# A change to a kernel

A Trainium2 kernel in raw Bass. Each change is traced through the code before it is run; then its result is given, and at the end why.

## The inputs

From the reference program:

~~~python
kernel_name = 'mk_seq_preln_d2_jaxref_r8_10a7f3'
~~~

The reference program's inputs, by name, type and shape:

~~~text
L0_attn_x: float32 [4, 512, 256]
L0_attn_Wq: float32 [256, 256]
L0_attn_Wk: float32 [256, 256]
L0_attn_Wv: float32 [256, 256]
L0_attn_Wo: float32 [256, 256]
L0_ffn_W_up: float32 [1024, 256]
L0_ffn_W_gate: float32 [1024, 256]
L0_ffn_W_down: float32 [256, 1024]
L1_attn_w_qkv: float32 [768, 256]
L1_attn_b_qkv: float32 [768]
L1_attn_w_out: float32 [256, 256]
L1_attn_b_out: float32 [256]
L1_ffn_gate_w: float32 [16, 256]
L1_ffn_gate_b: float32 [16]
L1_ffn_w1_shared: float32 [256, 176]
L1_ffn_w2_shared: float32 [176, 256]
L1_ffn_w3_shared: float32 [256, 176]
L1_ffn_w1_routed: float32 [16, 256, 176]
L1_ffn_w2_routed: float32 [16, 176, 256]
L1_ffn_w3_routed: float32 [16, 256, 176]
~~~

## The kernel

This version passes the check below. Parts that the changes do not touch are left out, as marked.

~~~python
from contextlib import ExitStack
import concourse.bass as bass
from concourse import mybir
ALU = mybir.AluOpType
ACT = mybir.ActivationFunctionType
F32 = mybir.dt.float32
F32R = mybir.dt.float32r
BF16 = mybir.dt.bfloat16
X = mybir.AxisListType.X
P = 128
D = 256
KH = D // P
B, T = 4, 512
TJ = T // P
NTOK = B * T
NH, HD = 16, 16
NP = NH // 2
HS = 64
Q_LO, K_LO, AUX = 16, 32, 48
FF = 1024
FM = FF // P
# ... lines 22 to 26 left out
GROUP = 16
NEG = -1.0e30
EPS = 1e-5
TEPS = 1e-8
# ... lines 31 to 38 stand in the diff
LAG = 2
T_BANK, PO_BANK = 6, 7
LOGIT_BANK = PO_BANK
TURN_AT = ((0, 0), (1, 1), (2, 1), (3, 1))
def attention_order():
    order = []
    for s in range(-1, NP + LAG + 1):
        done = s - LAG - 1
# ... lines 47 to 61 left out
        if 0 <= s - LAG < NP:
            order.append(("value", s - LAG, TJ - 1))
    return order
ORDER = attention_order()
UNITS = [x for x in ORDER if x[0] in ("score", "scoreT")]
# ... lines 67 to 72 stand in the diff
def unit_slot(unit):
    return UNITS.index(unit) % 3
def load_expert_step(sp, wstage, u, slot, w1, w3, w2, done):
    ats = [w1[:, bass.ts(u, PAIR)], w3[:, bass.ts(u, PAIR)], w2[bass.ts(u, PAIR), :]]
# ... lines 77 to 83 stand in the diff
        def sem(name):
            return ctx.enter_context(nc.semaphore(name))
        ps = ctx.enter_context(nc.psum_tensor("ps", [P, 8, 512], F32))
        wq0 = sb("wq0", [P, 2, KH, 3 * D], F32R)
        wo0s = sb("wo0s", [P, 2, KH, D], F32R)
# ... lines 89 to 91 left out
        tup = sb("tup", [P, KH, FF], F32R)
        tgate = sb("tgate", [P, KH, FF], F32R)
        tdown = sb("tdown", [P, FM, D], F32R)
# ... lines 95 to 98 left out
        thalf = sb("thalf", [P, 3])
        tnhalf = sb("tnhalf", [P, 3])
# ... lines 101 to 105 left out
        ident = sb("ident", [P, P])
# ... lines 107 to 109 left out
        epsc = sb("epsc", [P, TJ])
        halfc = sb("halfc", [P, TJ])
        xin = sb("xin", [P, TJ, D])
        xres = sb("xres", [P, TJ, D])
        xn = sb("xn", [P, TJ, D])
        xt = sb("xt", [P, 2, KH, T], F32R)
        xt0 = sb("xt0", [P, 2, KH, T], F32R)
# ... lines 117 to 125 left out
        mv = sb("mv", [P, 2, TJ, 2])
        vareps = sb("vareps", [P, 2, TJ])
        rstd = sb("rstd", [P, 2, TJ])
# ... lines 129 to 135 left out
        score = sb("score", [P, TJ, LOGIT_PAD])
# ... lines 137 to 146 left out
        qk1 = big[:, 0:4096].rearrange("p (l m t) -> p l m t", l=2, m=4)
        ptr = big[:, 4096:8192].rearrange("p (l m t) -> p l m t", l=2, m=TJ)
        q1 = qv[:, 0:2 * T].rearrange("p (a t) -> p a t", a=2)
        q2 = qv[:, 2 * T:4 * T].rearrange("p (a t) -> p a t", a=2)
        v1 = qv[:, :].rearrange("p (l j n) -> p l j n", l=2, j=TJ)
        gated = pt[:, 0]
        hid = pt[:, 1]
        p1 = pt[:, 0:2].rearrange("p a h t -> p (a h) t")
        w_loaded = [sem("w_loaded_even"), sem("w_loaded_odd")]
        bias_loaded = sem("bias_loaded")
        qkv0_split = sem("qkv0_split")
        split = sem("split")
# ... lines 159 to 165 stand in the diff
        x_loaded = sem("x_loaded")
        stats_done = [sem("stats0_done"), sem("stats_done")]
        aggr_done = [sem("aggr0_done"), sem("aggr_done")]
        vareps_done = [sem("vareps0_done"), sem("vareps_done")]
        rstd_done = [sem("rstd0_done"), sem("rstd_done")]
        xn_ready = [sem("xn0_ready"), sem("xn_ready")]
        xt0_psum = sem("xt0_psum")
        xt0_hi = sem("xt0_hi")
        xt0_lo = sem("xt0_lo")
        xt_psum = sem("xt_psum")
        xt_hi = sem("xt_hi")
        xt_lo = sem("xt_lo")
# ... lines 178 to 183 left out
        turn_read = sem("turn_read")
# ... lines 185 to 193 left out
        attn_psum = sem("attn_psum")
        x1_ready = sem("x1_ready")
# ... lines 196 to 201 left out
        x2_ready = sem("x2_ready")
# ... lines 203 to 218 left out
        bias_added = sem("bias_added")
# ... lines 220 to 226 stand in the diff
        probs_ready = sem("probs_ready")
        probt_psum = sem("probt_psum")
        probt_ready = sem("probt_ready")
        N_CONSTS = 12
# ... lines 231 to 233 left out
        UP, DOWN = 5, 7
        def staged(n):
            rows, cols = loads[n].shape
            c = rows // P
            return stage[:, n % 2, 0:c * cols].rearrange("p (c n) -> p c n", c=c)
# ... lines 239 to 241 left out
        def _(sp):
# ... lines 243 to 265 left out
            with sp.Fori(0, B - 1) as b:
                batch(b, True)
            batch(B - 1, False)
            sp.wait_ge(xt_psum, (B - 1) * 2 * NXT + 2 * XT_CTX + 2)
            load_expert_step(sp, wstage, 0, 0, w1, w3, w2, first_loaded)
# ... lines 271 to 279 stand in the diff
            pool.memset(mask_k[:], 0.0).then_inc(const_zero, 1)
            pool.memset(epsc[:], EPS).then_inc(consts, 1)
            pool.memset(halfc[:], -0.5).then_inc(consts, 1)
            pool.wait_ge(const_zero, 4)
            for m in (ident, identb):
                pool.affine_select(out=m[:], in_=m[:], compare_op=ALU.not_equal, fill=1.0, base=0,
                                   pattern=[[-1, P]], channel_multiplier=1).then_inc(consts, 1)
            pool.affine_select(out=mask_q[:], in_=mask_q[:], compare_op=ALU.is_ge, fill=NEG, base=0,
# ... lines 288 to 293 stand in the diff
            pool.memset(ka[P // 2:P, :, :].bitcast(F32), 0.0).then_inc(consts, 1)
            pool.wait_ge(consts, 9)
            pool.memset(kb[0:P // 2, :, :].bitcast(F32), 0.0).then_inc(consts, 1)
# ... lines 297 to 307 stand in the diff
                    loaded(pool, n)
# ... lines 309 to 315 stand in the diff
                    pool.wait_ge(scale_step, 4 * k + 1)
                    pool.tensor_scalar(tscale[:, k:k + 1], abstot[:, k:k + 1], 1.0 / (FF * D), TEPS,
                                       ALU.mult, ALU.add).then_inc(scale_step, 1)
                    pool.wait_ge(scale_step, 4 * k + 2)
                    pool.tensor_scalar(thalf[:, k:k + 1], tscale[:, k:k + 1], 0.5, 0.0,
                                       ALU.mult, ALU.add).then_inc(scale_step, 1)
# ... lines 322 to 344 stand in the diff
                pool.memset(qkt[:, :, NH:2 * NH, AUX:AUX + 2].bitcast(F32), 1.0).then_inc(pads_ready, 1)
                pool.memset(qkt[:, :, NH:2 * NH, AUX + 2:HS].bitcast(F32), 0.0).then_inc(pads_ready, 1)
            def rest(b, more):
                rstd_of(b * 3 + 1, 1)
# ... lines 349 to 357 left out
                pool.tensor_tensor(xres[:], xres[:], bo[:].rearrange("p (a n) -> p a n", a=1).to_broadcast([P, TJ, D]),
                                   ALU.add).then_inc(bias_added, 1)
                if more:
                    pool.wait_ge(xt_psum, b * 2 * NXT + 2 * XT_CTX + 2)
                    pool.tensor_tensor(pfence[:], epsc[:, 0:1], epsc[:, 0:1], ALU.add)
# ... lines 363 to 369 stand in the diff
                rest(b, True)
            rest(B - 1, False)
        @block.vector
# ... lines 373 to 388 stand in the diff
                if bias is None:
                    dve.tensor_tensor(xt[:, 1, kh], bank, xt[:, 0, kh].bitcast(F32), ALU.subtract)\
                        .then_inc(xt_lo, 1)
# ... lines 392 to 402 stand in the diff
                dve.tensor_tensor(qkt[:, j, 0:NH, Q_LO:Q_LO + HD], bank[:, 0:NH],
                                  qkt[:, j, 0:NH, 0:HD].bitcast(F32), ALU.subtract).then_inc(qk_lo, 1)
                dve.tensor_tensor(qkt[:, j, NH:2 * NH, K_LO:K_LO + HD], bank[:, NH:2 * NH],
                                  qkt[:, j, NH:2 * NH, 0:HD].bitcast(F32), ALU.subtract).then_inc(qk_lo, 1)
            def attention(b, first):
                for event in ORDER:
                    kind, p, u = event
                    if kind == "turn_k":
                        dve.wait_ge(turned, b * len(TURNS) + TURNS.index(event) + 1)
# ... lines 412 to 417 stand in the diff
                        dve.wait_ge(scored, b * 32 + n + 1)
                        dve.tensor_reduce(negm[:, p % 2, u], ps[:, 2 * s:2 * s + 2, 0:P * (u + 1)], X, ALU.max,
                                          negate=True).then_inc(max_done, 1)
                        if u == TJ - 1:
                            dve.wait_ge(max_done, b * 32 + n + 1)
                            aux = qkt[:, :, 2 * p:2 * p + 2, AUX]
                            dve.tensor_copy(aux, negm[:, p % 2]).then_inc(m_part, 1)
# ... lines 425 to 430 stand in the diff
                        g = p
                        dve.wait_ge(turned, b * len(TURNS) + TURNS.index(event) + 1)
# ... lines 433 to 435 left out
                        dve.tensor_tensor(xn[:, :, 4 * HD * g:4 * HD * (g + 1)].rearrange("p j (h c) -> p j h c", h=4),
# ... lines 437 to 449 stand in the diff
                    dve.wait_ge(up_psum, b * 2 * FM + 2 * m + 2)
# ... lines 451 to 453 left out
                    dve.tensor_tensor(hid[:, r], ps[:, 2 * r + 1], gated[:, r], ALU.mult).then_inc(hid_done, 1)
                    if more and m == LN0_AGGR - 1:
                        dve.wait_ge(x_loaded, b * 16 + 32)
# ... lines 457 to 463 stand in the diff
                    dve.wait_ge(down_psum, b * TJ + j + 1)
                    if j == 0:
# ... lines 466 to 471 stand in the diff
                    dve.scalar_tensor_tensor(qk1[:, 1, m], ps[:, m], bqk[:, m:m + 1], qk1[:, 0, m].bitcast(F32),
                                             ALU.add, ALU.subtract).then_inc(qk1_lo, 1)
# ... lines 474 to 497 left out
                for kh in range(KH):
                    low_half(b, XT_CTX, kh, bv[:, kh:kh + 1])
                for j in range(TJ):
                    dve.wait_ge(out1_psum, b * TJ + j + 1)
# ... lines 502 to 507 stand in the diff
                if part == 0:
                    dve.wait_ge(elog_done, b + 1)
                    dve.tensor_scalar(prob[:], elog[:], 1.0, None, ALU.add).then_inc(route, 1)
                    dve.wait_ge(route, at + 1)
                    dve.reciprocal(elog[:], prob[:]).then_inc(route, 1)
                elif part == 1:
                    dve.wait_ge(route, at + 2)
                    dve.tensor_tensor(s, elog[:], gb[:].rearrange("p (a e) -> p a e", a=1).to_broadcast(
                        [P, TJ, NE]), ALU.add).then_inc(route, 1)
                elif part == 2:
                    dve.wait_ge(route, at + 3)
                    dve.memset(fence[:], 0.0)
                    for j in range(TJ):
                        dve.max(top8[:, j], score[:, j]).then_inc(route, 1)
                elif part == 3:
                    dve.wait_ge(route, at + 3 + TJ)
                    dve.tensor_reduce(topsum[:], top8[:, :, 0:TOP_K], X, ALU.add).then_inc(route, 1)
                    dve.tensor_copy(top4[:, :, 0:TOP_K], top8[:, :, 0:TOP_K]).then_inc(route, 1)
                elif part == 4:
                    dve.wait_ge(route, at + 5 + TJ)
                    dve.reciprocal(topinv[:], topsum[:]).then_inc(route, 1)
                    for j in range(TJ):
                        dve.match_replace(others[:, j], top4[:, j], score[:, j], -3.0e38).then_inc(route, 1)
                elif part == 5:
                    dve.wait_ge(route, at + 6 + 2 * TJ)
                    dve.tensor_tensor(prob[:], others[:, :, 0:NE], s, ALU.not_equal).then_inc(route, 1)
                    dve.wait_ge(route, at + 7 + 2 * TJ)
                    dve.tensor_tensor(prob[:], prob[:], s, ALU.mult).then_inc(route, 1)
                else:
# ... lines 537 to 585 stand in the diff
            rest(B - 1, False)
            for part in range(ROUTER_PARTS):
                router(B - 1, part)
        @block.scalar
        def _(act):
            def high_half(b, t, kh, bias=None):
                bank = ps[:, XT_BANK[t] + kh]
                act.wait_ge(xt_psum, b * 2 * NXT + 2 * t + kh + 1)
                if bias is None:
# ... lines 595 to 604 stand in the diff
                    bank = ps[:, 2 * (j % 2)].rearrange("p (h a c) -> p h a c", h=2 * NH, a=1)
                    act.activation(qkt[:, j, 0:NH, 0:AUX].rearrange("p h (a c) -> p h a c", c=HD)[:, :, 0:3:2],
                                   bank[:, 0:NH].to_broadcast([P, NH, 2, HD]), ACT.Copy).then_inc(qk_hi, 1)
# ... lines 608 to 618 left out
            def attention(b, first):
                for event in ORDER:
                    kind, p, u = event
                    if kind in ("turn_k", "turn_q", "turn_shifted_q"):
# ... lines 623 to 633 left out
                                act.wait_ge(scored_t, b * 32 + TJ * (p - 1))
# ... lines 635 to 640 stand in the diff
                        w = T - P * u
# ... lines 642 to 646 left out
                    elif kind == "copy_out":
                        act.wait_ge(pv_done, b * 32 + 8 * (p + 1))
# ... lines 649 to 663 stand in the diff
                def high(m):
                    act.wait_ge(hid_done, b * FM + m + 1)
                    act.activation(hs[:, 0, m], hid[:, m % 2], ACT.Copy).then_inc(h_hi, 1)
# ... lines 667 to 675 left out
            def second_attention(b):
# ... lines 677 to 687 left out
                for i in range(TJ):
                    act.activation(ptr[:, 0, i], ps[:, 4 + i], ACT.Copy).then_inc(pt1_hi, 1)
# ... lines 690 to 707 stand in the diff
                act.wait_ge(logits_psum, b + 1)
                act.activation(elog[:], ps[:, LOGIT_BANK, 0:TJ * NE].rearrange("p (j e) -> p j e", j=TJ), ACT.Exp,
# ... lines 710 to 719 stand in the diff
            rest(B - 1, False)
            act.wait_ge(kept, 32 * B - 16)
# ... lines 722 to 736 stand in the diff
            def product(out, left, right, start=True, stop=True):
                terms = [(l, r, kh) for kh in range(KH) for l, r in ((0, 0), (1, 0), (0, 1))]
                for n, (l, r, kh) in enumerate(terms):
                    mm = pe.matmul(out, left(l, kh), right(r, kh), start=start and n == 0,
                                   stop=stop and n == len(terms) - 1)
                return mm
# ... lines 743 to 749 stand in the diff
                for j in range(TJ):
# ... lines 751 to 757 left out
                    product(ps[:, 2 * r + 1, 0:D], tokens, lambda part, kh: wq0[:, part, kh, 2 * D:3 * D])\
                        .then_inc(qkv_psum, 1)
            def turn_probs(b):
                pe.wait_ge(probs_ready, b + 1)
# ... lines 762 to 767 stand in the diff
                for event in ORDER:
                    kind, p, u = event
                    if kind.startswith("turn"):
                        n = TURNS.index(event)
# ... lines 772 to 810 left out
                    elif kind == "value":
# ... lines 812 to 818 left out
                        for h in range(2):
                            at = 32 * (2 * (p % 2) + h)
# ... lines 821 to 839 stand in the diff
                        for part in range(2):
                            mm = pe.matmul(ps[:, 4 + j, 0:D], hs[:, part, m, P * j:P * (j + 1)], tdown[:, m],
                                           start=m == 0 and part == 0, stop=m == FM - 1 and part == 1)
# ... lines 843 to 857 left out
            def second_attention(b, more):
# ... lines 859 to 878 left out
                for hh in range(KH):
                    for i in range(TJ):
                        if hh == 0:
                            pe.wait_ge(pt1_lo, b * TJ + i + 1)
                        for l, r in ((0, 0), (1, 0), (0, 1)):
                            mm = pe.matmul(ps[:, hh], v1[:, l, i, P * hh:P * (hh + 1)], ptr[:, r, i],
                                           start=i == 0 and l == 0 and r == 0, stop=i == TJ - 1 and r == 1)
                    mm.then_inc(xt_psum, 1)
                halves_ready(b, XT_CTX)
# ... lines 888 to 921 stand in the diff
        def sem(name):
            return ctx.enter_context(nc.semaphore(name))
        ps = ctx.enter_context(nc.psum_tensor("eps", [P, 8, 512], F32))
        routing = sb("routing", [P, 2, 2, NTOK])
        x3 = sb("x3", [P, NTOK // P, D])
        acc = sb("acc", [P, KH, NTOK])
        ident = sb("eident", [P, P])
# ... lines 929 to 951 left out
        acc_zeroed = sem("acc_zeroed")
# ... lines 953 to 966 left out
        def _(sp):
            def load_routing(u, slot):
                for s in range(2):
                    at = (2 * u + s - 2) * (P // GROUP)
                    rows = routing_d[bass.ds(at, P // GROUP), :].rearrange("(g a) n -> g a n", a=1)
                    sp.dma_start(routing[:, slot, s], rows.to_broadcast([P // GROUP, GROUP, NTOK]))\
                        .then_inc(routing_loaded[slot], 16)
            def load(u, slot):
# ... lines 975 to 980 stand in the diff
                load(2 * k, 0)
                load(2 * k + 1, 1)
            for c in range(B):
                sp.wait_ge(summed, c + 1)
# ... lines 985 to 988 left out
        def _(pool):
# ... lines 990 to 999 left out
            def step(u, slot):
                for n in range(NU):
                    pool.wait_ge(y_hi, NU * u + n + 1)
                    pool.tensor_tensor(ys[:, n % 4, 1], y[:, n % 2], ys[:, n % 4, 0].bitcast(F32), ALU.subtract)\
# ... lines 1004 to 1010 stand in the diff
# ... lines 1011 to 1043 left out
        def _(dve):
# ... lines 1045 to 1051 left out
            def step(u, slot, routed_round):
                shared = isinstance(u, int) and u == 0
                for n in range(NU):
# ... lines 1055 to 1069 left out
                    if n % 2 and not (shared and n == 1):
                        c = n // 2 - 1
                        if c < 0:
# ... lines 1073 to 1078 stand in the diff
                step(2 * k + 1, 1, k + 1)
                step(2 * k + 2, 0, k + 1)
            step(NPAIRS - 1, 1, LOOPS + 1)
            accumulate(B * NPAIRS - 1, B - 1)
# ... lines 1083 to 1090 left out
        def _(pe):
# ... lines 1092 to 1130 left out
            for c in range(B):
# ... lines 1132 to 1136 left out
                for j in range(TJ):
                    for half in range(KH):
                        at = D * (j % 2) + P * half
                        first = T * c + P * j
                        mm = pe.transpose(ps[:, 4 * (c % 2) + j // 2, at:at + P], acc[:, half, first:first + P],
                                          ident[:])
                mm.then_inc(acc_turned, 1)
def program(nc, t, out):
# ... lines 1145 to 1161 stand in the diff
    from concourse.bass_utils import run_bass_kernel_spmd as run
# ... lines 1163 to 1195 left out
~~~

## The check

Each version is built for the chip and then run in the instruction-level simulator with its race detector on. The run must end, and the outputs must be finite and agree with the reference within bounds. A version can fail by a data race, a semaphore race, a deadlock, NaN or inf, wrong values, a read of memory that it has not written, or a refusal by the build. The simulator fills memory that was never written with NaN and refuses most reads of bytes that still belong to an earlier tile.

## Change 1, to the kernel above

~~~diff
--- before.py
+++ after.py
@@ -31,8 +31,10 @@
 LOGIT_PAD = 20
 XT_Z, XT_LN1, XT_LN2, XT_CTX, XT_LN3 = range(5)
 NXT = 5
-XT_BANK = {XT_Z: 0, XT_LN1: 0, XT_LN2: 0, XT_CTX: 0, XT_LN3: 4}
+XT_BANK = {XT_Z: 2, XT_LN1: 0, XT_LN2: 0, XT_CTX: 0, XT_LN3: 4}
 XT0_BANK = 2
+WO_BANK = (4, 5, 0, 1)
+HALF = T // 2
 ROUTER_PARTS = 7
 ROUTER_PAIR = 1
 LN0_AGGR = 4
@@ -67,6 +69,12 @@
 TURNS = [x for x in ORDER if x[0].startswith("turn")]
 TURN_READS = {"turn_k": 2, "turn_q": 1, "turn_shifted_q": 1, "turn_out": 1}
 N_TURN_READS = sum(TURN_READS[k] for k, _, _ in TURNS)
+TERNARY_AT = ((4, 0), (5, 3), (7, 3))
+ABS_AT = (("scoreT", 0, 0), ("scoreT", 1, 0), ("scoreT", 3, 0))
+NORM3_AT = ORDER[0]
+LOGITS_AT = ("score", 0, 1)
+Z_AT = ("value", NP - 1, TJ - 2)
+assert NORM3_AT[0] == "turn_k"
 def turn_reads(event):
     n = TURNS.index(event)
     return sum(TURN_READS[k] for k, _, _ in TURNS[: n + 1])
@@ -77,7 +85,7 @@
     for k in range(3):
         sp.dma_start(wstage[:, slot, k], ats[k].rearrange("(c p) n -> p c n", p=P)).then_inc(done, 16)
 def layers(nc, x, wqkv0, wo0, w_up, w_gate, w_down, wqkv1, bqk1, bv1, wo1, bo1, gate_w, gate_b,
-           w1, w3, w2, x3_d, routing_d, stage, below, absout, xt4, big, wstage):
+           w1, w3, w2, x3_d, routing_d, stage, below, absout, xt4, big, wstage, kept):
     with ExitStack() as ctx:
         def sb(name, shape, dt=F32):
             return ctx.enter_context(nc.sbuf_tensor(name, shape, dt))
@@ -159,7 +167,7 @@
         split_end = sem("split_end")
         abs_summed = sem("abs_summed")
         scale_step = sem("scale_step")
-        tern_step = sem("tern_step")
+        below_done = sem("below_done")
         ternary = sem("ternary")
         const_zero = sem("const_zero")
         consts = sem("consts")
@@ -220,7 +228,6 @@
         x3_ready = sem("x3_ready")
         x3_stored = sem("x3_stored")
         first_loaded = sem("first_loaded")
-        kept = sem("kept")
         logits_psum = sem("logits_psum")
         elog_done = sem("elog_done")
         route = sem("route")
@@ -271,9 +278,17 @@
             load_expert_step(sp, wstage, 1, 1, w1, w3, w2, first_loaded)
             sp.wait_ge(first_loaded, 96)
             sp.wait_ge(x3_stored, 16 * B)
-            sp.wait_ge(kept, 32 * B)
         @block.gpsimd
         def _(pool):
+            def rstd_of(count, k):
+                for g in range(2):
+                    tiles = slice(2 * g, 2 * g + 2)
+                    pool.wait_ge(aggr_done[k], TJ * count - 2 + 2 * g)
+                    pool.tensor_tensor(vareps[:, k, tiles], mv[:, k, tiles, 1], epsc[:, tiles], ALU.add)\
+                        .then_inc(vareps_done[k], 1)
+                    pool.wait_ge(vareps_done[k], 2 * count - 1 + g)
+                    pool.tensor_tensor(rstd[:, k, tiles], vareps[:, k, tiles], halfc[:, tiles], ALU.pow)\
+                        .then_inc(rstd_done[k], 1)
             pool.memset(ident[:], 0.0).then_inc(const_zero, 1)
             pool.memset(identb[:], 0.0).then_inc(const_zero, 1)
             pool.memset(mask_q[:], 0.0).then_inc(const_zero, 1)
@@ -288,6 +303,8 @@
                                pattern=[[-1, P]], channel_multiplier=1).then_inc(consts, 1)
             pool.affine_select(out=mask_k[:], in_=mask_k[:], compare_op=ALU.is_ge, fill=NEG, base=0,
                                pattern=[[1, P]], channel_multiplier=-1).then_inc(consts, 1)
+            pool.wait_ge(consts, 2)
+            rstd_of(1, 0)
             pool.memset(vh[:, :, :, HD:HD + 1], 1.0).then_inc(consts, 1)
             pool.memset(vh[:, :, :, HD + 1:32], 0.0).then_inc(consts, 1)
             pool.wait_ge(consts, 8)
@@ -297,11 +314,6 @@
             pool.wait_ge(consts, 10)
             pool.memset(score[:, :, NE:LOGIT_PAD], NEG).then_inc(consts, 1)
             pool.memset(top4[:, :, TOP_K:8], NEG).then_inc(consts, 1)
-            def rstd_of(count, k):
-                pool.wait_ge(aggr_done[k], TJ * count)
-                pool.tensor_tensor(vareps[:, k], mv[:, k, :, 1], epsc[:], ALU.add).then_inc(vareps_done[k], 1)
-                pool.wait_ge(vareps_done[k], count)
-                pool.tensor_tensor(rstd[:, k], vareps[:, k], halfc[:], ALU.pow).then_inc(rstd_done[k], 1)
             def prepare_weights():
                 parts = {1: wo0s, 2: wq1, 3: wo1s, 4: gws}
                 for n, w in parts.items():
@@ -309,7 +321,7 @@
                     pool.tensor_copy(w[:, 0], staged(n)).then_inc(split, 1)
                     pool.wait_ge(split, n)
                     pool.tensor_tensor(w[:, 1], staged(n), w[:, 0].bitcast(F32), ALU.subtract).then_inc(split_end, 1)
-                for k, w in enumerate((tup, tgate, tdown)):
+                for k in range(3):
                     pool.wait_ge(abs_summed, k + 1)
                     pool.partition_all_reduce(abstot[:, k:k + 1], abssum[:, k:k + 1], P,
                                               bass.bass_isa.ReduceOp.add).then_inc(scale_step, 1)
@@ -322,23 +334,10 @@
                     pool.tensor_scalar(tnhalf[:, k:k + 1], tscale[:, k:k + 1], -0.5, 0.0,
                                        ALU.mult, ALU.add).then_inc(scale_step, 1)
                     pool.wait_ge(scale_step, 4 * k + 4)
-                    flat = w[:, :, :].rearrange("p c n -> p (c n)")
-                    for h in range(2):
-                        part = slice(1024 * h, 1024 * h + 1024)
-                        src = stage[:, (UP + k) % 2, part]
-                        steps = 5 * k + 3 * h
-                        pool.tensor_scalar(below[:], src, tnhalf[:, k:k + 1], 1.0, ALU.is_lt, ALU.mult)\
-                            .then_inc(tern_step, 1)
-                        pool.wait_ge(tern_step, steps + 1)
-                        pool.tensor_scalar(src, src, thalf[:, k:k + 1], 1.0, ALU.is_gt, ALU.mult)\
-                            .then_inc(tern_step, 1)
-                        pool.wait_ge(tern_step, steps + 2)
-                        pool.tensor_tensor(flat[:, part], src, below[:], ALU.subtract)\
-                            .then_inc(tern_step if h == 0 else split_end, 1)
-                        if h == 0:
-                            pool.wait_ge(tern_step, steps + 3)
-                        else:
-                            pool.wait_ge(split_end, 5 + k)
+                    if k == 2:
+                        pool.wait_ge(split_end, 5)
+                    pool.tensor_scalar(below[:, k % 2], stage[:, (UP + k) % 2], tnhalf[:, k:k + 1], 1.0,
+                                       ALU.is_lt, ALU.mult).then_inc(below_done, 1)
                 pool.tensor_tensor(tsgd[:], tscale[:, 1:2], tscale[:, 2:3], ALU.mult).then_inc(ternary, 1)
             def pads():
                 pool.memset(qkt[:, :, 0:NH, AUX:HS].bitcast(F32), 0.0).then_inc(pads_ready, 1)
@@ -363,7 +362,6 @@
                     pads()
                 rstd_of(b * 3 + 3, 1)
             pads()
-            rstd_of(1, 0)
             prepare_weights()
             pool.wait_ge(bias_loaded, 64)
             with pool.Fori(0, B - 1) as b:
@@ -373,16 +371,22 @@
         def _(dve):
             def statistics(k, j, src):
                 dve.bn_stats(stats[:, k, j], src[:, j]).then_inc(stats_done[k], 1)
-            def aggregate(count, k):
-                dve.wait_ge(stats_done[k], TJ * count)
+            def aggregate(count, k, g):
+                dve.wait_ge(stats_done[k], TJ * count - 2 + 2 * g)
                 dve.memset(fence[:], 0.0)
-                for j in range(TJ):
+                for j in (2 * g, 2 * g + 1):
                     dve.bn_aggr(mv[:, k, j], stats[:, k, j]).then_inc(aggr_done[k], 1)
             def normalised(count, k, src):
-                dve.wait_ge(rstd_done[k], count)
-                for j in range(TJ):
+                for j in range(TJ):
+                    if j % 2 == 0:
+                        dve.wait_ge(rstd_done[k], 2 * count - 1 + j // 2)
                     dve.tensor_scalar(xn[:, j], src[:, j], mv[:, k, j, 0:1], rstd[:, k, j:j + 1],
                                       ALU.subtract, ALU.mult).then_inc(xn_ready[k], 1)
+            def tile_statistics(b, n, j, ready):
+                dve.wait_ge(ready, b * TJ + j + 1)
+                statistics(1, j, xres)
+                if j % 2:
+                    aggregate(b * 3 + n, 1, j // 2)
             def low_half(b, t, kh, bias=None):
                 bank = ps[:, XT_BANK[t] + kh]
                 dve.wait_ge(xt_hi, b * 2 * NXT + 2 * t + kh + 1)
@@ -392,11 +396,17 @@
                 else:
                     dve.scalar_tensor_tensor(xt[:, 1, kh], bank, bias, xt[:, 0, kh].bitcast(F32),
                                              ALU.add, ALU.subtract).then_inc(xt_lo, 1)
+            def low_tokens(b, t, g):
+                at = slice(HALF * g, HALF * (g + 1))
+                dve.wait_ge(xt_hi, b * 2 * NXT + 2 * t + g + 1)
+                dve.tensor_tensor(xt[:, 1, :, at], ps[:, XT_BANK[t]:XT_BANK[t] + KH, at], xt[:, 0, :, at].bitcast(F32),
+                                  ALU.subtract).then_inc(xt_lo, 1)
             def low_halves0(b):
-                for kh in range(KH):
-                    dve.wait_ge(xt0_hi, b * 2 + kh + 1)
-                    dve.tensor_tensor(xt0[:, 1, kh], ps[:, XT0_BANK + kh], xt0[:, 0, kh].bitcast(F32), ALU.subtract)\
-                        .then_inc(xt0_lo, 1)
+                for g in range(2):
+                    at = slice(HALF * g, HALF * (g + 1))
+                    dve.wait_ge(xt0_hi, b * 2 + g + 1)
+                    dve.tensor_tensor(xt0[:, 1, :, at], ps[:, XT0_BANK:XT0_BANK + KH, at],
+                                      xt0[:, 0, :, at].bitcast(F32), ALU.subtract).then_inc(xt0_lo, 1)
             def low_heads(b, j):
                 dve.wait_ge(qk_hi, b * 8 + 2 * j + 2)
                 bank = ps[:, 2 * (j % 2)].rearrange("p (h c) -> p h c", h=2 * NH)
@@ -412,6 +422,8 @@
                         if p >= 4:
                             dve.wait_ge(scored_t, b * 32 + TJ * (p - 3))
                         dve.tensor_copy(kb[P // 2:P, p % 4], ps[P // 2:P, T_BANK]).then_inc(turn_read, 1)
+                        if event == NORM3_AT and not first:
+                            low_norm3(b - 1)
                     elif kind == "score":
                         n = TJ * p + u
                         s = unit_slot(event)
@@ -425,6 +437,13 @@
                             dve.wait_ge(m_part, b * NP + p + 1)
                             dve.tensor_tensor(qkt[:, :, 2 * p:2 * p + 2, AUX + 1], negm[:, p % 2],
                                               aux.bitcast(F32), ALU.subtract).then_inc(m_ready, 1)
+                        if first and (p, u) in TERNARY_AT:
+                            k = TERNARY_AT.index((p, u))
+                            w = (tup, tgate, tdown)[k]
+                            dve.wait_ge(below_done, k + 1)
+                            dve.scalar_tensor_tensor(w[:, :, :].rearrange("p c n -> p (c n)"), stage[:, (UP + k) % 2],
+                                                     thalf[:, k:k + 1], below[:, k % 2], ALU.is_gt, ALU.subtract)\
+                                .then_inc(split_end, 1)
                         if not first and p >= ROUTER_PAIR and TJ * (p - ROUTER_PAIR) + u < ROUTER_PARTS:
                             router(b - 1, TJ * (p - ROUTER_PAIR) + u)
                     elif kind == "turn_out":
@@ -437,13 +456,16 @@
                                           rows[:, :, :, 0:HD],
                                           zinv[:].rearrange("p j (h a) -> p j h a", a=1).to_broadcast([P, TJ, 4, HD]),
                                           ALU.mult).then_inc(turn_read, 1)
-                for kh in range(KH):
-                    low_half(b, XT_Z, kh)
+                    if event == Z_AT:
+                        low_half(b, XT_Z, 0)
+                low_half(b, XT_Z, 1)
                 if not first:
                     dve.wait_ge(x3_stored, b * 16)
                 for j in range(TJ):
                     dve.wait_ge(attn_psum, b * TJ + j + 1)
-                    dve.tensor_tensor(xres[:, j], ps[:, 2 + j, 0:D], xin[:, j], ALU.add).then_inc(x1_ready, 1)
+                    dve.tensor_tensor(xres[:, j], ps[:, WO_BANK[j], 0:D], xin[:, j], ALU.add).then_inc(x1_ready, 1)
+                    if j:
+                        tile_statistics(b, 1, j - 1, x1_ready)
             def feed_forward(b, more):
                 for m in range(FM):
                     r = m % 2
@@ -457,7 +479,8 @@
                         for j in range(TJ):
                             statistics(0, j, xin)
                     elif more and m == LN0_AGGR:
-                        aggregate(b + 2, 0)
+                        aggregate(b + 2, 0, 0)
+                        aggregate(b + 2, 0, 1)
                     elif more and m == LN0_AGGR + 2:
                         normalised(b + 2, 0, xin)
                 for j in range(TJ):
@@ -466,6 +489,8 @@
                         dve.wait_ge(ternary, 1)
                     dve.scalar_tensor_tensor(xres[:, j], ps[:, 4 + j, 0:D], tsgd[:, 0:1], xres[:, j],
                                              ALU.mult, ALU.add).then_inc(x2_ready, 1)
+                    if j:
+                        tile_statistics(b, 2, j - 1, x2_ready)
             def second_attention(b):
                 for m in range(4):
                     dve.wait_ge(qk1_hi, b * 4 + m + 1)
@@ -502,6 +527,11 @@
                     if j == 0:
                         dve.wait_ge(bias_added, b + 1)
                     dve.tensor_tensor(xres[:, j], ps[:, 4 + j, 0:D], xres[:, j], ALU.add).then_inc(x3_ready, 1)
+                    if j:
+                        tile_statistics(b, 3, j - 1, x3_ready)
+            def low_norm3(b):
+                for g in range(2):
+                    low_tokens(b, XT_LN3, g)
             def router(b, part):
                 at = b * N_ROUTE
                 s = score[:, :, 0:NE]
@@ -537,49 +567,41 @@
                     dve.wait_ge(route, at + 8 + 2 * TJ)
                     dve.tensor_tensor(probs[:], prob[:], topinv[:].rearrange(
                         "p (j a) -> p j a", a=1).to_broadcast([P, TJ, NE]), ALU.mult).then_inc(probs_ready, 1)
-            dve.wait_ge(qkv0_split, 1)
-            dve.tensor_tensor(wq0[:, 1], staged(0), wq0[:, 0].bitcast(F32), ALU.subtract).then_inc(qkv0_split, 1)
-            dve.wait_ge(bias_loaded, 64)
             def rest(b, more):
-                for j in range(TJ):
-                    dve.wait_ge(x1_ready, b * TJ + j + 1)
-                    statistics(1, j, xres)
-                aggregate(b * 3 + 1, 1)
+                tile_statistics(b, 1, TJ - 1, x1_ready)
                 normalised(b * 3 + 1, 1, xres)
-                for kh in range(KH):
-                    low_half(b, XT_LN1, kh)
+                for g in range(2):
+                    low_tokens(b, XT_LN1, g)
                 feed_forward(b, more)
-                for j in range(TJ):
-                    dve.wait_ge(x2_ready, b * TJ + j + 1)
-                    statistics(1, j, xres)
-                aggregate(b * 3 + 2, 1)
+                tile_statistics(b, 2, TJ - 1, x2_ready)
                 if more:
                     low_halves0(b + 1)
                 normalised(b * 3 + 2, 1, xres)
-                for kh in range(KH):
-                    low_half(b, XT_LN2, kh)
+                for g in range(2):
+                    low_tokens(b, XT_LN2, g)
                 second_attention(b)
-                for j in range(TJ):
-                    dve.wait_ge(x3_ready, b * TJ + j + 1)
-                    statistics(1, j, xres)
-                aggregate(b * 3 + 3, 1)
+                tile_statistics(b, 3, TJ - 1, x3_ready)
                 if more:
                     low_heads(b + 1, 0)
                 normalised(b * 3 + 3, 1, xres)
                 if more:
                     for j in range(1, TJ):
                         low_heads(b + 1, j)
-                for kh in range(KH):
-                    low_half(b, XT_LN3, kh)
+                else:
+                    low_norm3(b)
             dve.wait_ge(x_loaded, 16)
             for j in range(TJ):
                 statistics(0, j, xin)
-            aggregate(1, 0)
+                if j % 2:
+                    aggregate(1, 0, j // 2)
             normalised(1, 0, xin)
+            dve.wait_ge(qkv0_split, 1)
+            dve.tensor_tensor(wq0[:, 1], staged(0), wq0[:, 0].bitcast(F32), ALU.subtract).then_inc(qkv0_split, 1)
             low_halves0(0)
             for j in range(TJ):
                 low_heads(0, j)
             attention(0, True)
+            dve.wait_ge(bias_loaded, 64)
             with dve.Fori(0, B - 1) as b:
                 rest(b, True)
                 attention(b + 1, False)
@@ -595,10 +617,15 @@
                     act.activation(xt[:, 0, kh], bank, ACT.Copy).then_inc(xt_hi, 1)
                 else:
                     act.activation(xt[:, 0, kh], bank, ACT.Identity, bias=bias).then_inc(xt_hi, 1)
+            def high_tokens(b, t, g):
+                at = slice(HALF * g, HALF * (g + 1))
+                act.wait_ge(xt_psum, b * 2 * NXT + 2 * t + g + 1)
+                act.activation(xt[:, 0, :, at], ps[:, XT_BANK[t]:XT_BANK[t] + KH, at], ACT.Copy).then_inc(xt_hi, 1)
             def high_halves0(b):
-                for kh in range(KH):
-                    act.wait_ge(xt0_psum, b * 2 + kh + 1)
-                    act.activation(xt0[:, 0, kh], ps[:, XT0_BANK + kh], ACT.Copy).then_inc(xt0_hi, 1)
+                for g in range(2):
+                    at = slice(HALF * g, HALF * (g + 1))
+                    act.wait_ge(xt0_psum, b * 2 + g + 1)
+                    act.activation(xt0[:, 0, :, at], ps[:, XT0_BANK:XT0_BANK + KH, at], ACT.Copy).then_inc(xt0_hi, 1)
             def high_heads(b):
                 for j in range(TJ):
                     act.wait_ge(qkv_psum, b * TJ + j + 1)
@@ -635,6 +662,8 @@
                         act.wait_ge(turned, b * len(TURNS) + TURNS.index(event) + 1)
                         rows = P // 2 if kind == "turn_k" else P
                         act.activation(to, ps[0:rows, T_BANK], ACT.Copy).then_inc(turn_read, 1)
+                        if event == NORM3_AT and not first:
+                            high_norm3(b - 1)
                     elif kind == "scoreT":
                         n = TJ * p + u
                         s = unit_slot(event)
@@ -649,15 +678,18 @@
                         if p >= 2:
                             act.wait_ge(turned, b * len(TURNS) + TURNS.index(("turn_out", p - 2, 0)) + 1)
                         act.activation(ot[:, p % 2], ps[:, PO_BANK], ACT.Copy).then_inc(out_copied, 1)
-                    if first and event in (("scoreT", 1, 0), ("scoreT", 3, 0), ("scoreT", 5, 0)):
-                        k = p // 2
+                    if first and event in ABS_AT:
+                        k = ABS_AT.index(event)
                         loaded(act, UP + k)
                         act.activation(absout[:], stage[:, (UP + k) % 2, :], ACT.Abs,
                                        accum_out=abssum[:, k:k + 1]).then_inc(abs_summed, 1)
-                if not first:
-                    act.wait_ge(kept, b * 32 - 16)
-                for kh in range(KH):
-                    high_half(b, XT_Z, kh)
+                    if event == LOGITS_AT and not first:
+                        keep_norm3(b - 1)
+                    if event == Z_AT:
+                        if not first:
+                            act.wait_ge(kept, b * 32 - 16)
+                        high_half(b, XT_Z, 0)
+                high_half(b, XT_Z, 1)
                 if not first:
                     keep_routing(b - 1)
             def feed_forward(b):
@@ -690,18 +722,23 @@
                 for kh in range(KH):
                     high_half(b, XT_CTX, kh, bv[:, kh:kh + 1])
             def rest(b, more):
-                for kh in range(KH):
-                    high_half(b, XT_LN1, kh)
+                for g in range(2):
+                    high_tokens(b, XT_LN1, g)
                 feed_forward(b)
                 if more:
                     high_halves0(b + 1)
-                for kh in range(KH):
-                    high_half(b, XT_LN2, kh)
+                for g in range(2):
+                    high_tokens(b, XT_LN2, g)
                 second_attention(b)
                 if more:
                     high_heads(b + 1)
-                for kh in range(KH):
-                    high_half(b, XT_LN3, kh)
+                else:
+                    high_norm3(b)
+                    keep_norm3(b)
+            def high_norm3(b):
+                for g in range(2):
+                    high_tokens(b, XT_LN3, g)
+            def keep_norm3(b):
                 act.wait_ge(xt_lo, b * 2 * NXT + 2 * NXT)
                 act.dma_start(xt4[:, bass.ts(b, 2 * KH)].bitcast(F32), xt[:].rearrange("p l k t -> p (l k) t").bitcast(F32))\
                     .then_inc(kept, 16)
@@ -710,10 +747,10 @@
                                scale=-1.0).then_inc(elog_done, 1)
             loaded(act, 0)
             act.activation(wq0[:, 0], staged(0), ACT.Copy).then_inc(qkv0_split, 1)
-            act.wait_ge(bias_loaded, 64)
             high_halves0(0)
             high_heads(0)
             attention(0, True)
+            act.wait_ge(bias_loaded, 64)
             with act.Fori(0, B - 1) as b:
                 rest(b, True)
                 attention(b + 1, False)
@@ -722,15 +759,17 @@
             keep_routing(B - 1)
         @block.tensor
         def _(pe):
-            def turn_halves(bank, src, done, ready):
-                for kh in range(KH):
-                    for j in range(TJ):
-                        if kh == 0:
-                            ready(j)
-                        mm = pe.transpose(ps[:, bank + kh, P * j:P * (j + 1)], src[:, j, P * kh:P * (kh + 1)], ident[:])
-                    mm.then_inc(done, 1)
-            def turn_norm(b, t, n):
-                turn_halves(XT_BANK[t], xn, xt_psum, lambda j: pe.wait_ge(xn_ready[1], b * 12 + TJ * (n - 1) + j + 1))
+            def turn_half(bank, kh, src):
+                for j in range(TJ):
+                    mm = pe.transpose(ps[:, bank + kh, P * j:P * (j + 1)], src[:, j, P * kh:P * (kh + 1)], ident[:])
+                mm.then_inc(xt_psum, 1)
+            def turn_norm(bank, done, ready, count):
+                for j in range(TJ):
+                    pe.wait_ge(ready, count + j + 1)
+                    for kh in range(KH):
+                        mm = pe.transpose(ps[:, bank + kh, P * j:P * (j + 1)], xn[:, j, P * kh:P * (kh + 1)], ident[:])
+                    if j % 2:
+                        mm.then_inc(done, 1)
             def halves_ready(b, t):
                 for kh in range(KH):
                     pe.wait_ge(xt_lo, b * 2 * NXT + 2 * t + kh + 1)
@@ -743,7 +782,7 @@
             def x_tile(j):
                 return lambda part, kh: xt[:, part, kh, P * j:P * (j + 1)]
             def turn_norm0(b):
-                turn_halves(XT0_BANK, xn, xt0_psum, lambda j: pe.wait_ge(xn_ready[0], b * TJ + j + 1))
+                turn_norm(XT0_BANK, xt0_psum, xn_ready[0], b * TJ)
             def project(b):
                 for kh in range(KH):
                     pe.wait_ge(xt0_lo, b * 2 + kh + 1)
@@ -762,6 +801,8 @@
                 for j in range(TJ):
                     mm = pe.transpose(ps[0:NE, T_BANK, P * j:P * (j + 1)], probs[:, j], ident[:])
                 mm.then_inc(probt_psum, 1)
+            def turn_norm3(b):
+                turn_norm(XT_BANK[XT_LN3], xt_psum, xn_ready[1], b * 12 + 2 * TJ)
             def attention(b, first):
                 pe.wait_ge(qk_lo, b * 8 + 8)
                 pe.wait_ge(pads_ready, b * 3 + 3)
@@ -821,19 +862,31 @@
                             mm = pe.matmul(ps[at:at + 32, PO_BANK, P * u:T], vh[:, u, 2 * p + h],
                                            pt[:, n % 3, h, 0:w], start=u == 0, stop=u == TJ - 1)
                         mm.then_inc(pv_done, 1)
-                turn_halves(XT_BANK[XT_Z], xn, xt_psum,
-                            lambda j: pe.wait_ge(turn_read, b * N_TURN_READS + N_TURN_READS))
+                    if not first and event == NORM3_AT:
+                        turn_norm3(b - 1)
+                    if not first and event == LOGITS_AT:
+                        logits(b - 1)
+                    if event == Z_AT:
+                        pe.wait_ge(turn_read, b * N_TURN_READS + turn_reads(("turn_out", 1, 0)))
+                        turn_half(XT_BANK[XT_Z], 0, xn)
+                pe.wait_ge(turn_read, b * N_TURN_READS + N_TURN_READS)
+                turn_half(XT_BANK[XT_Z], 1, xn)
                 if not first:
                     turn_probs(b - 1)
-                halves_ready(b, XT_Z)
                 pe.wait_ge(split_end, 1)
-                for j in range(TJ):
-                    product(ps[:, 2 + j, 0:D], x_tile(j), lambda part, kh: wo0s[:, part, kh]).then_inc(attn_psum, 1)
+                for kh in range(KH):
+                    pe.wait_ge(xt_lo, b * 2 * NXT + 2 * XT_Z + kh + 1)
+                    for j in range(TJ):
+                        for l, r in ((0, 0), (1, 0), (0, 1)):
+                            mm = pe.matmul(ps[:, WO_BANK[j], 0:D], x_tile(j)(l, kh), wo0s[:, r, kh],
+                                           start=kh == 0 and l == 0 and r == 0, stop=kh == 1 and r == 1)
+                        if kh == 1:
+                            mm.then_inc(attn_psum, 1)
                 if not first:
                     pe.wait_ge(probt_ready, b)
             def feed_forward(b):
                 halves_ready(b, XT_LN1)
-                pe.wait_ge(ternary, 1)
+                pe.wait_ge(split_end, 7)
                 def down(m):
                     pe.wait_ge(h_lo, b * FM + m + 1)
                     for j in range(TJ):
@@ -888,34 +941,36 @@
                 pe.wait_ge(split_end, 3)
                 for j in range(TJ):
                     product(ps[:, 4 + j, 0:D], x_tile(j), lambda part, kh: wo1s[:, part, kh]).then_inc(out1_psum, 1)
-            def router(b):
+            def logits(b):
                 halves_ready(b, XT_LN3)
                 pe.wait_ge(split_end, 4)
                 for j in range(TJ):
                     mm = product(ps[:, LOGIT_BANK, NE * j:NE * (j + 1)], x_tile(j), lambda part, kh: gws[:, part, kh])
                 mm.then_inc(logits_psum, 1)
             def rest(b, more):
-                turn_norm(b, XT_LN1, 1)
+                turn_norm(XT_BANK[XT_LN1], xt_psum, xn_ready[1], b * 12 + 0)
                 feed_forward(b)
                 if more:
                     turn_norm0(b + 1)
-                turn_norm(b, XT_LN2, 2)
+                turn_norm(XT_BANK[XT_LN2], xt_psum, xn_ready[1], b * 12 + 4)
                 second_attention(b, more)
                 if more:
                     project(b + 1)
-                turn_norm(b, XT_LN3, 3)
-                router(b)
-            pe.wait_ge(consts, N_CONSTS)
+                else:
+                    turn_norm3(b)
+                    logits(b)
+            pe.wait_ge(consts, 4)
             turn_norm0(0)
             pe.wait_ge(qkv0_split, 2)
             project(0)
+            pe.wait_ge(consts, N_CONSTS)
             attention(0, True)
             with pe.Fori(0, B - 1) as b:
                 rest(b, True)
                 attention(b + 1, False)
             rest(B - 1, False)
             turn_probs(B - 1)
-def experts(nc, w1, w3, w2, x3_d, routing_d, xt4, wstage, out):
+def experts(nc, w1, w3, w2, x3_d, routing_d, xt4, wstage, kept, out):
     with ExitStack() as ctx:
         def sb(name, shape, dt=F32):
             return ctx.enter_context(nc.sbuf_tensor(name, shape, dt))
@@ -975,6 +1030,7 @@
                 sp.wait_ge(y_ready, NU * (u - 1))
                 load_expert_step(sp, wstage, u, slot, w1, w3, w2, w_loaded[slot])
                 load_routing(u, slot)
+            sp.wait_ge(kept, 32 * B)
             load_routing(1, 1)
             sp.dma_start(x3[:], x3_d.rearrange("(j p) n -> p j n", p=P)).then_inc(x3_loaded, 16)
             with sp.Fori(1, LOOPS + 1) as k:
@@ -1004,7 +1060,6 @@
                         .then_inc(y_lo, 1)
                     if n == 3 and not (isinstance(u, int) and u == NPAIRS - 1):
                         split_low(u + 1, 1 - slot)
-            pool.memset(acc[:], 0.0).then_inc(acc_zeroed, 1)
             split_low(0, 0)
             steps(pool, step)
         @block.scalar
@@ -1073,6 +1128,7 @@
                             accumulate(B * u - 1, B - 1)
                         else:
                             accumulate(B * u + c, c)
+            dve.memset(acc[:], 0.0).then_inc(acc_zeroed, 1)
             dve.wait_ge(acc_zeroed, 1)
             step(0, 0, None)
             with dve.Fori(0, LOOPS) as k:
@@ -1145,17 +1201,18 @@
     x3_d = nc.dram_tensor("x3_kept", [NTOK, D], F32).ap()
     routing_d = nc.dram_tensor("routing_kept", [HID // GROUP, NTOK], F32).ap()
     with ExitStack() as ctx:
-        with nc.sbuf_tensor("stage", [P, 2, 2048], F32) as stage, nc.sbuf_tensor("below", [P, 1024], F32) as below, \
+        with nc.sbuf_tensor("stage", [P, 2, 2048], F32) as stage, nc.sbuf_tensor("below", [P, 2, 2048], BF16) as below, \
                 nc.sbuf_tensor("absout", [P, 2048], BF16) as absout:
             pass
         xt4 = ctx.enter_context(nc.sbuf_tensor("xt4", [P, B * 2 * KH, T], F32R))
         with nc.sbuf_tensor("wstage", [P, 2, 3, 2, PAIR], F32) as wstage:
             pass
         big = ctx.enter_context(nc.sbuf_tensor("big", [P, 8192], F32R))
+        kept = ctx.enter_context(nc.semaphore("kept"))
         layers(nc, t["x"], t["wqkv0"], t["wo0"], t["w_up"], t["w_gate"], t["w_down"], t["wqkv1"], t["bqk1"], t["bv1"],
                t["wo1"], t["bo1"], t["gate_w"], t["gate_b"], t["w1"], t["w3"], t["w2"], x3_d, routing_d,
-               stage, below, absout, xt4, big, wstage)
-        experts(nc, t["w1"], t["w3"], t["w2"], x3_d, routing_d, xt4, wstage, out)
+               stage, below, absout, xt4, big, wstage, kept)
+        experts(nc, t["w1"], t["w3"], t["w2"], x3_d, routing_d, xt4, wstage, kept, out)
 def kernel(**inputs):
     import numpy as np
     import concourse.bacc as bacc
~~~

### Trace

1. The diff, hunk by hunk.
- Constants: `XT_Z` moves to banks 2,3. `WO_BANK = (4, 5, 0, 1)`, `HALF = 256`.
- New events `TERNARY_AT`, `ABS_AT`, `NORM3_AT`, `LOGITS_AT`, `Z_AT = ("value", 7, 2)`.
- `kept` is now created in `program`. `tern_step` becomes `below_done`. The SP wait on `kept` moves into `experts`.
- Pool: `rstd_of` works in two halves and its first call moves up among the constants. The ternary loop shrinks to one `is_lt` per k into `below[:, k % 2]`.
- DVE: statistics per tile pair, `low_tokens` over token halves of two banks, the ternary step inside `attention`, `low_norm3` at `NORM3_AT`, later `qkv0_split` and `bias_loaded` waits.
- ACT: `high_tokens`, `high_norm3`, `keep_norm3`, new `ABS_AT`, Z halves split around `Z_AT`.
- PE: `turn_norm` loops j outside kh, `turn_norm3` and `logits` move into the next `attention`, the `wo0s` product runs kh-outer, `ternary` wait becomes `split_end >= 7`, `consts >= 4` at the start.
- Experts: `acc` memset moves from Pool to DVE. `below` becomes [P, 2, 2048] bf16.

2. `rstd_of`. For count 1, g=0 waits `aggr_done >= 2`, then `vareps_done >= 1`; g=1 waits 4 and 2. `aggregate` gives two increments per g, and `normalised` waits `rstd_done` 1 at j=0 and 2 at j=2. For count 12 the values are 46, 48 and 23, 24. `tile_statistics(b, n, 1)` waits `stats_done >= 4*count - 2`, exactly the statistics issued so far. These counts agree.

3. `consts`. `epsc` and `halfc` give 1 and 2; four `affine_select` follow with 3 to 6; then `pool.wait_ge(consts, 2)`. Is 2 met only by the two memsets? `pool.wait_ge(const_zero, 4)` stands between them and the selects, but it names `const_zero`, not `consts`. On PE, `pe.wait_ge(consts, 4)` must cover `ident` (the third increment) while the fifth and sixth follow with no wait between. All twelve increments come from Pool alone. The Trainium skill, page "GPSIMD Engine Reference", states that each Q7 core is strict in its own share and that an instruction completes when all eight cores are done, but it warns that consecutive instructions are no barrier between cores. Each core finishes N before N+1, so the counts 2 and 4 name the first two and first four instructions. A semaphore race is not shown here.

4. `xt_psum` order. Per batch: Z gives 1,2; LN1 3,4; LN2 5,6; CTX 7,8; LN3 9,10. `turn_norm3(b - 1)` sits at `ORDER[0]` of `attention(b)`, before `Z_AT`, so for b=1 the values 9,10 precede 11,12. `xn_ready[1]` base `b*12 + 8` matches the old `TJ*(3-1)`. ACT and DVE keep the same order for `xt_hi` and `xt_lo`.

5. The rewritten `turn_norm`, first trip, `turn_norm0(0)`, banks 2 and 3. j=0 writes columns 0:128 of both banks, j=1 columns 128:256, then `xt0_psum` becomes 1. j=2 waits only `xn_ready[0] >= 3` and writes columns 256:384 of banks 2 and 3; j=3 writes 384:512 and `xt0_psum` becomes 2.
ACT: `act.wait_ge(xt0_psum, b * 2 + g + 1)` with g=0 passes at 1 and reads `ps[:, 2:4, 0:256]` on all 128 partitions. DVE: `dve.wait_ge(xt0_hi, 1)` then reads the same region.

6. Does anything keep the PE writes of j=2,3 apart from the ACT read of g=0? The only wait inside the loop is `pe.wait_ge(ready, count + j + 1)`, fed by DVE `normalised`, which waits on `rstd_done` and knows nothing of `xt0_hi`. ACT g=0 waits only for the j=1 transpose. So ACT reads banks 2,3 while PE may write banks 2,3, in other columns. In the old code the increment came after all four tiles of bank `bank + kh`, and PE then moved to the other bank. The Trainium skill, page "PSUM — Partial Sum Buffer", states that two engines on one bank and quadrant collide even at disjoint columns, and that guards must be by bank and quadrant, not address. This is a bank conflict with no order.

7. A second pair in the same banks. ACT g=1 waits `xt0_psum >= 2` and reads `ps[:, 2:4, 256:512]`. DVE g=0 waits `xt0_hi >= 1` and reads `ps[:, 2:4, 0:256]`. ACT g=1 has no wait on `xt0_lo`. The same page counts a ScalarE read against a VectorE read as a collision. In the old code ACT read bank 3 while DVE read bank 2. The pattern repeats for LN1 and LN2 in banks 0,1 and LN3 in banks 4,5, for b=0 to 3.

8. LN3 in banks 4,5 inside `attention`. `unit_slot` gives s=2 for `UNITS[2]`, which writes `ps[:, 4:6]`. That score must follow `low_norm3`. `logits` waits `halves_ready(b, XT_LN3)` at ("score", 0, 1). The order of `UNITS` and the PE score lines are left out, so this is not decided.

9. Z in banks 2,3 at ("value", 7, 2). Slot 1 occupies banks 2,3, and the last scoreT units may still use it. The deciding lines of `ORDER` and the PE waits are left out. The wait for ("turn_out", 1, 0) covers `xn` columns 0:128, since each g writes 64 columns.

10. The `wo0s` product. Groups j=0..3 use banks 4,5,0,1, one open group per bank, `start` at kh=0 and `stop` at kh=1, r=1. They avoid banks 2,3, which DVE still reads for Z half 1. DVE reads `WO_BANK[j]` after `attn_psum`.

11. Ternary. Pool gives `split_end` 1 to 4; DVE gives 5, 6, 7. Can DVE's increment mix with Pool's? The last Pool subtract has no printed Pool wait on `split_end >= 4` before `below_done`; `loaded` is left out, so that link is open. `below[:, 0]` is reused at k=2 after `split_end >= 5`, the DVE read for k=0. PE waits 7 before `tup`, `tgate`, `tdown`. Values 0 and 1 are exact in bf16; both DVE inputs are SBUF from partition 0. `tsgd` stays guarded by `dve.wait_ge(ternary, 1)`.

12. `keep_norm3(b - 1)` reads `xt` by DMA after `xt_lo >= 10b`. The overwrite at `Z_AT` waits `kept >= 32b - 16`: for b=1, 16, that DMA. `logits` reads `xt` on PE before `turn_half`, whose increment ACT awaits. In `experts`, `sp.wait_ge(kept, 128)` precedes `load_routing`. Whether PE's reads of `xt4` are covered lies in omitted lines, though `act.wait_ge(kept, 32 * B - 16)` remains. The DVE memset of `acc` is followed by its own `acc_zeroed` wait. `below` grows from 4096 to 8192 bytes; the total cannot be formed.

13. Weighing. The counts close and no wait cycle appears in the printed lines. The conflict of steps 6 and 7 is unordered on every schedule and arises in the first `turn_norm0(0)`, ahead of the open points in steps 8, 9 and 11. The bytes are disjoint, so a detector that went by address alone would miss it, but the check names bank conflicts. The forecast is a data race on PSUM banks 2 and 3.

Verdict before the run: it fails with a data race (chance of passing: 22 in 100).

### Result

The version failed with a data race.

~~~text
PsumBankConflict: PSUM bank conflict (core 0): Activation READ(ps) and the earlier PE WRITE(ps) both use PSUM bank 2, partitions 0-31, and nothing orders them: the earlier instruction is PE instruction #5 and engine Activation is only synchronized with PE instructions through #4.
Prior Instruction I-2278 :  PE Matmult wait:S[xn0_ready]>=3 out=[dt.float32@ps_set+1280:[[4096, 128], [1, 128]]] in=[dt.float32@ident_set:[[128, 128], [1, 128]], dt.float32@xn_set+512:[[1024, 128], [1, 128]]] start_tensor_calc=True stop_tensor_calc=True is_transpose=True tile_size=(128, 128) tile_position=(0, 0) 
Current Instruction I-1467 : ACT Activation wait:S[xt0_psum]>=1 out=[dt.float32r@xt0_set:[[2048, 128], [512, 2], [1, 256]]] in=[dt.float32@ps_set+1024:[[4096, 128], [512, 2], [1, 256]], 0, 1, 0] func=ActivationFunctionType.Copy  update:S[xt0_hi]++1
~~~

## Trying a fix

Steps 5 and 6 found it: I-2278 (PE #5, `ps_set+1280`, `xn0_ready` 3) is the j=2, kh=0 transpose into bank 2. I-1467 reads that bank from 1024 after `xt0_psum` 1, covering only PE #4. Repair: one bank per token half, in all five places.

~~~diff
--- before.py
+++ after.py
@@ -400,5 +400,6 @@
                 at = slice(HALF * g, HALF * (g + 1))
                 dve.wait_ge(xt_hi, b * 2 * NXT + 2 * t + g + 1)
-                dve.tensor_tensor(xt[:, 1, :, at], ps[:, XT_BANK[t]:XT_BANK[t] + KH, at], xt[:, 0, :, at].bitcast(F32),
+                bank = ps[:, XT_BANK[t] + g].rearrange("p (k t) -> p k t", k=KH)
+                dve.tensor_tensor(xt[:, 1, :, at], bank, xt[:, 0, :, at].bitcast(F32),
                                   ALU.subtract).then_inc(xt_lo, 1)
             def low_halves0(b):
@@ -406,5 +407,6 @@
                     at = slice(HALF * g, HALF * (g + 1))
                     dve.wait_ge(xt0_hi, b * 2 + g + 1)
-                    dve.tensor_tensor(xt0[:, 1, :, at], ps[:, XT0_BANK:XT0_BANK + KH, at],
+                    bank = ps[:, XT0_BANK + g].rearrange("p (k t) -> p k t", k=KH)
+                    dve.tensor_tensor(xt0[:, 1, :, at], bank,
                                       xt0[:, 0, :, at].bitcast(F32), ALU.subtract).then_inc(xt0_lo, 1)
             def low_heads(b, j):
@@ -621,10 +623,12 @@
                 at = slice(HALF * g, HALF * (g + 1))
                 act.wait_ge(xt_psum, b * 2 * NXT + 2 * t + g + 1)
-                act.activation(xt[:, 0, :, at], ps[:, XT_BANK[t]:XT_BANK[t] + KH, at], ACT.Copy).then_inc(xt_hi, 1)
+                bank = ps[:, XT_BANK[t] + g].rearrange("p (k t) -> p k t", k=KH)
+                act.activation(xt[:, 0, :, at], bank, ACT.Copy).then_inc(xt_hi, 1)
             def high_halves0(b):
                 for g in range(2):
                     at = slice(HALF * g, HALF * (g + 1))
                     act.wait_ge(xt0_psum, b * 2 + g + 1)
-                    act.activation(xt0[:, 0, :, at], ps[:, XT0_BANK:XT0_BANK + KH, at], ACT.Copy).then_inc(xt0_hi, 1)
+                    bank = ps[:, XT0_BANK + g].rearrange("p (k t) -> p k t", k=KH)
+                    act.activation(xt0[:, 0, :, at], bank, ACT.Copy).then_inc(xt0_hi, 1)
             def high_heads(b):
                 for j in range(TJ):
@@ -768,5 +772,6 @@
                     pe.wait_ge(ready, count + j + 1)
                     for kh in range(KH):
-                        mm = pe.transpose(ps[:, bank + kh, P * j:P * (j + 1)], xn[:, j, P * kh:P * (kh + 1)], ident[:])
+                        at = HALF * kh + P * (j % 2)
+                        mm = pe.transpose(ps[:, bank + j // 2, at:at + P], xn[:, j, P * kh:P * (kh + 1)], ident[:])
                     if j % 2:
                         mm.then_inc(done, 1)
~~~

Tiles 0 and 1 now fill the first bank, tiles 2 and 3 the second, each as two 256-column blocks by `kh`. ACT and DVE read bank `g` alone, in turn, so both conflicts go; semaphore counts and the layout of `xt` and `xt0` stay. Each half fills 2 KiB exactly. A second fault may still appear in `NORM3_AT`, `Z_AT` or the hand-over to `experts`, which rest partly on left-out lines. A pass is the likelier outcome. Chance of passing: 70 in 100.

The patched version failed with a data race.

~~~text
RaceCondition: Single-core race (core 0)
WRITE(fence) without proper synchronization with prior op WRITE(fence) which is DVE instruction #124, but this WRITE is only synchronized with DVE instructions through #122.
Prior Instruction I-690 : DVE Memset wait:S[stats0_done]>=R[DVE_tmp_687] out=[dt.float32@fence_set:[[1, 128], [1, 1]]] mode=Const constant=0 
Current Instruction I-694 : DVE Memset wait:S[stats0_done]>=R[DVE_tmp_685] out=[dt.float32@fence_set:[[1, 128], [1, 1]]] mode=Const constant=0 
~~~

### A second try, on top of the first

The first try's bank conflict is gone; the message names a second fault that it hid. At `m == LN0_AGGR`, `aggregate(b + 2, 0, 0)` and `aggregate(b + 2, 0, 1)` stand back to back. Their `fence` memsets, I-690 (DVE #124) and I-694, both wait on `stats0_done`, but all four statistics came one m earlier, so the second wait reaches only #122. The change's split of one `aggregate` into two set this off. The second memset needs a wait on something issued after the first: the first pair's `bn_aggr` results, `aggr_done[0]` at 4*(b+1) + 2 = `TJ * (b + 2) - 2`. The pairs in `tile_statistics` and at the start need none: new `bn_stats` lie between the two memsets, and the second wait counts them.

~~~diff
--- before.py
+++ after.py
@@ -483,4 +483,5 @@
                     elif more and m == LN0_AGGR:
                         aggregate(b + 2, 0, 0)
+                        dve.wait_ge(aggr_done[0], TJ * (b + 2) - 2)
                         aggregate(b + 2, 0, 1)
                     elif more and m == LN0_AGGR + 2:
~~~

The wait counts the first pair's two `bn_aggr` increments, issued after memset I-690 on the same engine, so the second memset is ordered behind the first. The value is reached before any later instruction is needed, so no deadlock follows, and the second pair's increments come after the wait. The remaining risk is a third fault at `NORM3_AT`, in later batches or at the hand-over to `experts`, partly on left-out lines. A pass is more likely than not. Chance of passing: 72 in 100.

The patched version passed the check.

The run confirms both tries together: the bank conflict and the `fence` race are cured, and `turn_norm` still signals after each token half; the patched version was not run on a chip. No run tested the wait without the bank hunks, nor the five bank hunks one by one. Both memsets write 0.0, so the wait adds order rather than changing values. DVE now waits for the first `bn_aggr` pair. A wait at g=1 inside `aggregate` would be another place (not run).

## Why change 1 failed

The rule for the first fault comes from the Trainium skill, page "PSUM — Partial Sum Buffer": two engines must be kept apart per bank and quadrant, not per address. Before the change, the increment followed all four tiles of a bank, and PE moved to the other bank. By that page a chip would raise `PSUM_COLLISION` and could return wrong reads when the accesses overlap (not run).

The rule for the second, as the race detector applies it: two DVE writes to the same bytes need a wait that reaches the earlier write or an explicit drain between them, and program order alone is not taken as that. A count reached before the first write cannot supply it. Before the change, each `aggregate` held one memset, and new statistics always came between two calls.

The trace in hindsight. Steps 5 and 6 decided the first run, naming the reported pair. Step 7's conflict was not reported, and the patched version removes it. The trace missed the second fault: step 2 checks the counts of `aggregate`, which agree, but not its `fence` memset, which the change writes twice in a row in `feed_forward`. Step 10 is false in "banks 2,3, which DVE still reads for Z half 1": `low_half(b, XT_Z, 1)` reads bank 2 + 1 = 3 only. Step 13 is false in "the check names bank conflicts": the check names a data race, and only the message names the bank. Steps 8, 9, 11 and 12 left points open on left-out lines or totals. The patched version passed with those lines as the change left them, and likewise with the `consts` waits of step 3.

To carry over. When a change signals completion earlier so that a reader can start on part of a PSUM result, check which banks the producer still writes after the signal and which banks each other reader touches. Split the parts by bank or by quadrant, or order the accesses with a wait, since disjoint columns of one bank and quadrant still collide. When it splits a helper into two calls on DVE, check every scratch write in the helper: the second call needs a wait that reaches the first call's write or a later compute instruction of that engine, or an explicit drain.
